# Low halves of some weight quads moved to GpSimd between the gathers, with the next pass's first couples and quads prepared ahead

A Trainium2 kernel in raw Bass, reviewed for correctness before it was run.

## The reference

~~~python
import numpy as np
import jax
import jax.numpy as jnp
def _softmax(x, axis=-1):
    return jax.nn.softmax(x, axis=axis)
def _gelu(x):
    return jax.nn.gelu(x, approximate=True)
def _silu(x):
    return jax.nn.silu(x)
def _sigmoid(x):
    return jax.nn.sigmoid(x)
def _layernorm(x, axis=-1, eps=1e-05):
    m = jnp.mean(x, axis=axis, keepdims=True)
    v = jnp.var(x, axis=axis, keepdims=True)
    return (x - m) / jnp.sqrt(v + eps)
def _scatter_add(tgt, idx, src, axis=0):
    return tgt.at[idx].add(src)
def _segment_sum(src, seg, n):
    return jax.ops.segment_sum(src, seg, n)
kernel_name = 'mk_dlrm_tower_d1_rec_r8_e760a1'
def setup_inputs(seed: int=0):
    np.random.seed(seed)
    _w = jnp.asarray
    def _rec_inputs():
        import jax
        import jax.numpy as jnp
        _tk = jax.random.key(seed)
        dense_ctx = jax.random.normal(jax.random.fold_in(_tk, 190), (1024, 16), jnp.float32)
        ids = jnp.stack([jax.random.randint(jax.random.fold_in(_tk, 200 + f), (1024,), 0, v, jnp.int32) for f, v in enumerate([1000, 1000, 1000, 12500, 125000, 1250, 1250, 1000, 1250, 1250, 1250, 12500, 1250, 125000, 12500, 12500, 12500, 1250, 1250, 1000, 1250, 12500, 1000, 1250, 1000, 1250, 12500, 125000, 1000, 1250, 1250, 1250])], axis=1)
        tbl_0 = 0.05 * jax.random.normal(jax.random.fold_in(_tk, 500 + 0), (1000, 64), jnp.float32)
        tbl_1 = 0.05 * jax.random.normal(jax.random.fold_in(_tk, 500 + 1), (1000, 64), jnp.float32)
        tbl_2 = 0.05 * jax.random.normal(jax.random.fold_in(_tk, 500 + 2), (1000, 64), jnp.float32)
        tbl_3 = 0.05 * jax.random.normal(jax.random.fold_in(_tk, 500 + 3), (12500, 64), jnp.float32)
        tbl_4 = 0.05 * jax.random.normal(jax.random.fold_in(_tk, 500 + 4), (125000, 64), jnp.float32)
        tbl_5 = 0.05 * jax.random.normal(jax.random.fold_in(_tk, 500 + 5), (1250, 64), jnp.float32)
        tbl_6 = 0.05 * jax.random.normal(jax.random.fold_in(_tk, 500 + 6), (1250, 64), jnp.float32)
        tbl_7 = 0.05 * jax.random.normal(jax.random.fold_in(_tk, 500 + 7), (1000, 64), jnp.float32)
        tbl_8 = 0.05 * jax.random.normal(jax.random.fold_in(_tk, 500 + 8), (1250, 64), jnp.float32)
        tbl_9 = 0.05 * jax.random.normal(jax.random.fold_in(_tk, 500 + 9), (1250, 64), jnp.float32)
        tbl_10 = 0.05 * jax.random.normal(jax.random.fold_in(_tk, 500 + 10), (1250, 64), jnp.float32)
        tbl_11 = 0.05 * jax.random.normal(jax.random.fold_in(_tk, 500 + 11), (12500, 64), jnp.float32)
        tbl_12 = 0.05 * jax.random.normal(jax.random.fold_in(_tk, 500 + 12), (1250, 64), jnp.float32)
        tbl_13 = 0.05 * jax.random.normal(jax.random.fold_in(_tk, 500 + 13), (125000, 64), jnp.float32)
        tbl_14 = 0.05 * jax.random.normal(jax.random.fold_in(_tk, 500 + 14), (12500, 64), jnp.float32)
        tbl_15 = 0.05 * jax.random.normal(jax.random.fold_in(_tk, 500 + 15), (12500, 64), jnp.float32)
        tbl_16 = 0.05 * jax.random.normal(jax.random.fold_in(_tk, 500 + 16), (12500, 64), jnp.float32)
        tbl_17 = 0.05 * jax.random.normal(jax.random.fold_in(_tk, 500 + 17), (1250, 64), jnp.float32)
        tbl_18 = 0.05 * jax.random.normal(jax.random.fold_in(_tk, 500 + 18), (1250, 64), jnp.float32)
        tbl_19 = 0.05 * jax.random.normal(jax.random.fold_in(_tk, 500 + 19), (1000, 64), jnp.float32)
        tbl_20 = 0.05 * jax.random.normal(jax.random.fold_in(_tk, 500 + 20), (1250, 64), jnp.float32)
        tbl_21 = 0.05 * jax.random.normal(jax.random.fold_in(_tk, 500 + 21), (12500, 64), jnp.float32)
        tbl_22 = 0.05 * jax.random.normal(jax.random.fold_in(_tk, 500 + 22), (1000, 64), jnp.float32)
        tbl_23 = 0.05 * jax.random.normal(jax.random.fold_in(_tk, 500 + 23), (1250, 64), jnp.float32)
        tbl_24 = 0.05 * jax.random.normal(jax.random.fold_in(_tk, 500 + 24), (1000, 64), jnp.float32)
        tbl_25 = 0.05 * jax.random.normal(jax.random.fold_in(_tk, 500 + 25), (1250, 64), jnp.float32)
        tbl_26 = 0.05 * jax.random.normal(jax.random.fold_in(_tk, 500 + 26), (12500, 64), jnp.float32)
        tbl_27 = 0.05 * jax.random.normal(jax.random.fold_in(_tk, 500 + 27), (125000, 64), jnp.float32)
        tbl_28 = 0.05 * jax.random.normal(jax.random.fold_in(_tk, 500 + 28), (1000, 64), jnp.float32)
        tbl_29 = 0.05 * jax.random.normal(jax.random.fold_in(_tk, 500 + 29), (1250, 64), jnp.float32)
        tbl_30 = 0.05 * jax.random.normal(jax.random.fold_in(_tk, 500 + 30), (1250, 64), jnp.float32)
        tbl_31 = 0.05 * jax.random.normal(jax.random.fold_in(_tk, 500 + 31), (1250, 64), jnp.float32)
        _rk = jax.random.fold_in(_tk, 7)
        W_top1 = 0.0441942 * jax.random.normal(jax.random.fold_in(_tk, 801), (512, 512), jnp.float32)
        W_top2 = 0.0441942 * jax.random.normal(jax.random.fold_in(_tk, 802), (512, 256), jnp.float32)
        W_top3 = 0.0625 * jax.random.normal(jax.random.fold_in(_tk, 803), (256, 1), jnp.float32)
        b_top1 = jnp.zeros((512,), jnp.float32)
        b_top2 = jnp.zeros((256,), jnp.float32)
        return (dense_ctx, ids, tbl_0, tbl_1, tbl_2, tbl_3, tbl_4, tbl_5, tbl_6, tbl_7, tbl_8, tbl_9, tbl_10, tbl_11, tbl_12, tbl_13, tbl_14, tbl_15, tbl_16, tbl_17, tbl_18, tbl_19, tbl_20, tbl_21, tbl_22, tbl_23, tbl_24, tbl_25, tbl_26, tbl_27, tbl_28, tbl_29, tbl_30, tbl_31, W_top1, b_top1, W_top2, b_top2, W_top3)
    dense_ctx, ids, tbl_0, tbl_1, tbl_2, tbl_3, tbl_4, tbl_5, tbl_6, tbl_7, tbl_8, tbl_9, tbl_10, tbl_11, tbl_12, tbl_13, tbl_14, tbl_15, tbl_16, tbl_17, tbl_18, tbl_19, tbl_20, tbl_21, tbl_22, tbl_23, tbl_24, tbl_25, tbl_26, tbl_27, tbl_28, tbl_29, tbl_30, tbl_31, W_top1, b_top1, W_top2, b_top2, W_top3 = _rec_inputs()
    def _L0_rec_setup():
        import jax, jax.numpy as jnp
        import numpy as np
        FIELDS = 32
        EMBED = 64
        BATCH = 1024
        PAIR = FIELDS * (FIELDS - 1) // 2
        def _pair_ids(fields):
            pairs = np.array([(i, j) for i in range(fields - 1) for j in range(i + 1, fields)], dtype=np.int32)
            return (jnp.asarray(pairs[:, 0]), jnp.asarray(pairs[:, 1]))
        key = jax.random.key(seed)
        k1, k2 = jax.random.split(key)
        inputs = jax.random.normal(k1, (BATCH, FIELDS, EMBED), dtype=jnp.float32)
        w = 0.05 * jax.random.normal(k2, (PAIR, EMBED, EMBED), dtype=jnp.float32)
        return {'inputs': inputs, 'w': w}
    _L0_rec_all = _L0_rec_setup()
    _L0_rec_in = {k: v for k, v in _L0_rec_all.items() if k in ('w',)}
    del _L0_rec_all
    return {'dense_ctx': dense_ctx, 'ids': ids, 'tbl_0': tbl_0, 'tbl_1': tbl_1, 'tbl_2': tbl_2, 'tbl_3': tbl_3, 'tbl_4': tbl_4, 'tbl_5': tbl_5, 'tbl_6': tbl_6, 'tbl_7': tbl_7, 'tbl_8': tbl_8, 'tbl_9': tbl_9, 'tbl_10': tbl_10, 'tbl_11': tbl_11, 'tbl_12': tbl_12, 'tbl_13': tbl_13, 'tbl_14': tbl_14, 'tbl_15': tbl_15, 'tbl_16': tbl_16, 'tbl_17': tbl_17, 'tbl_18': tbl_18, 'tbl_19': tbl_19, 'tbl_20': tbl_20, 'tbl_21': tbl_21, 'tbl_22': tbl_22, 'tbl_23': tbl_23, 'tbl_24': tbl_24, 'tbl_25': tbl_25, 'tbl_26': tbl_26, 'tbl_27': tbl_27, 'tbl_28': tbl_28, 'tbl_29': tbl_29, 'tbl_30': tbl_30, 'tbl_31': tbl_31, 'W_top1': W_top1, 'b_top1': b_top1, 'W_top2': W_top2, 'b_top2': b_top2, 'W_top3': W_top3, 'L0_rec_w': _L0_rec_in['w']}
def reference(dense_ctx, ids, tbl_0, tbl_1, tbl_2, tbl_3, tbl_4, tbl_5, tbl_6, tbl_7, tbl_8, tbl_9, tbl_10, tbl_11, tbl_12, tbl_13, tbl_14, tbl_15, tbl_16, tbl_17, tbl_18, tbl_19, tbl_20, tbl_21, tbl_22, tbl_23, tbl_24, tbl_25, tbl_26, tbl_27, tbl_28, tbl_29, tbl_30, tbl_31, W_top1, b_top1, W_top2, b_top2, W_top3, L0_rec_w):
    import jax
    import jax.numpy as jnp
    def _L0_rec_ref(inputs, w):
        import jax, jax.numpy as jnp
        import numpy as np
        FIELDS = 32
        EMBED = 64
        BATCH = 1024
        PAIR = FIELDS * (FIELDS - 1) // 2
        def _pair_ids(fields):
            pairs = np.array([(i, j) for i in range(fields - 1) for j in range(i + 1, fields)], dtype=np.int32)
            return (jnp.asarray(pairs[:, 0]), jnp.asarray(pairs[:, 1]))
        ids_x, ids_y = _pair_ids(FIELDS)
        p = inputs[:, ids_x, :]
        q = inputs[:, ids_y, :]
        pw = jnp.einsum('bpi,pij->bpj', p, w)
        out = jnp.einsum('bpj,bpj->bp', pw, q)
        return out
    e = jnp.stack([tbl_0[ids[:, 0]], tbl_1[ids[:, 1]], tbl_2[ids[:, 2]], tbl_3[ids[:, 3]], tbl_4[ids[:, 4]], tbl_5[ids[:, 5]], tbl_6[ids[:, 6]], tbl_7[ids[:, 7]], tbl_8[ids[:, 8]], tbl_9[ids[:, 9]], tbl_10[ids[:, 10]], tbl_11[ids[:, 11]], tbl_12[ids[:, 12]], tbl_13[ids[:, 13]], tbl_14[ids[:, 14]], tbl_15[ids[:, 15]], tbl_16[ids[:, 16]], tbl_17[ids[:, 17]], tbl_18[ids[:, 18]], tbl_19[ids[:, 19]], tbl_20[ids[:, 20]], tbl_21[ids[:, 21]], tbl_22[ids[:, 22]], tbl_23[ids[:, 23]], tbl_24[ids[:, 24]], tbl_25[ids[:, 25]], tbl_26[ids[:, 26]], tbl_27[ids[:, 27]], tbl_28[ids[:, 28]], tbl_29[ids[:, 29]], tbl_30[ids[:, 30]], tbl_31[ids[:, 31]]], axis=1)
    z = _L0_rec_ref(e, L0_rec_w)
    z = z.reshape(z.shape[0], -1)
    h = jnp.concatenate([z, dense_ctx], axis=1)
    h = jnp.maximum(h @ W_top1 + b_top1, 0.0)
    h = jnp.maximum(h @ W_top2 + b_top2, 0.0)
    y = h @ W_top3
    return y
_drawn_inputs = setup_inputs
def setup_inputs(seed=0):
    import zlib
    import numpy as np
    out = dict(_drawn_inputs(seed))
    spreads = {'b_top1': (0.0, 0.1), 'b_top2': (0.0, 0.1)}
    factors = {'tbl_0': 6.501,
     'tbl_1': 5.968,
     'tbl_2': 5.791,
     'tbl_3': 5.427,
     'tbl_4': 4.961,
     'tbl_5': 6.49,
     'tbl_6': 5.802,
     'tbl_7': 5.008,
     'tbl_8': 5.6,
     'tbl_9': 5.824,
     'tbl_10': 5.786,
     'tbl_11': 5.262,
     'tbl_12': 5.217,
     'tbl_13': 5.163,
     'tbl_14': 5.799,
     'tbl_15': 5.619,
     'tbl_16': 5.125,
     'tbl_17': 6.087,
     'tbl_18': 5.061,
     'tbl_19': 5.75,
     'tbl_20': 5.258,
     'tbl_21': 5.324,
     'tbl_22': 5.897,
     'tbl_23': 5.896,
     'tbl_24': 5.653,
     'tbl_25': 5.573,
     'tbl_26': 5.782,
     'tbl_27': 5.623,
     'tbl_28': 6.027,
     'tbl_29': 5.853,
     'tbl_30': 5.813,
     'tbl_31': 6.111}
    for name, (base, spread) in spreads.items():
        noise = np.random.default_rng([zlib.crc32(name.encode()), seed]).standard_normal(out[name].shape)
        drawn = base * np.exp(spread * noise) if base else spread * noise
        out[name] = jnp.asarray(drawn.astype(out[name].dtype))
    for name, factor in factors.items():
        out[name] = (out[name] * factor).astype(out[name].dtype)
    return out
~~~

## The kernel before

This version passed the check below.

~~~python
from contextlib import ExitStack
import concourse.bass as bass
from concourse import mybir
FIELDS, EMBED, BATCH, DENSE = 32, 64, 1024, 16
PAIRS = FIELDS * (FIELDS - 1) // 2
P = 128
COLS = 512
PASSES = BATCH // COLS
CHUNKS = COLS // P
COUPLES = FIELDS // 2
TILES = COUPLES * COUPLES
QUAD = 4
QUADS = TILES // QUAD
DUOS = TILES // 2
BLOCK = 16
BLOCKS = QUADS // BLOCK
H1, H2 = 512, 256
MLP_DUOS = 4
SLOTS = DUOS + MLP_DUOS
PS_BUFS = 3
W_RING = 4
S_RING = 4
Q_RING = 4
PROD_RING = 2
LOOKAHEAD = 2
def tile_of(t):
    j = int(t ** 0.5 + 1e-9)
    return t - j * j, j
def first_duo(j):
    return j * j // 2
def transpose_at(j):
    return max(0, first_duo(j) - LOOKAHEAD)
def nth(h, n, per_pass):
    return h * per_pass + (per_pass + n)
def build(nc, out, ids, tables, wtiles, wtop1, btop1, wtop2, btop2, wtop3, dense_rows, eye, ones):
    f32, f32r, i32 = mybir.dt.float32, mybir.dt.float32r, mybir.dt.int32
    u32 = mybir.dt.uint32
    ALU = mybir.AluOpType
    ACT = mybir.ActivationFunctionType
    ctx = ExitStack()
    with ctx:
        def sb(name, shape, dt=f32):
            return ctx.enter_context(nc.sbuf_tensor(name, shape, dt))
        def ps(name, shape):
            return ctx.enter_context(nc.psum_tensor(name, shape, f32))
        def sem(name):
            return ctx.enter_context(nc.semaphore(name))
        rows = sb("rows", [P, COUPLES, CHUNKS, 2 * EMBED])
        xs = sb("xs", [P, FIELDS, COLS], f32r)
        qs = sb("qs", [P, Q_RING, COLS])
        wraw = sb("wraw", [P, W_RING, QUAD * P])
        whigh = sb("whigh", [P, S_RING, QUAD * P], f32r)
        wlow = sb("wlow", [P, S_RING, QUAD * P], f32r)
        prod = sb("prod", [P, PROD_RING * QUAD, COLS])
        zs = sb("zs", [P, BLOCKS, COLS])
        h1s = sb("h1s", [P, H1 // P, COLS])
        h2s = sb("h2s", [P, H2 // P, COLS])
        ys = sb("ys", [1, BATCH])
        wt1 = sb("wt1", [P, BLOCKS, H1])
        wt2 = sb("wt2", [P, H1 // P, H2])
        wt3 = sb("wt3", [P, H2 // P])
        b1 = sb("b1", [P, H1 // P])
        b2 = sb("b2", [P, H2 // P])
        idx = sb("idx", [P, PASSES * COUPLES * CHUNKS * 2], i32)
        ident = sb("ident", [P, P])
        window = sb("window", [P, 62])
        pbuf = ps("pbuf", [P, 2 * PS_BUFS, COLS])
        zacc = ps("zacc", [P, COLS])
        tps = ps("tps", [P, COLS])
        ids_loaded = sem("ids_loaded")
        consts_loaded = sem("consts_loaded")
        mlp_loaded = sem("mlp_loaded")
        gathered = [sem(f"gathered{j}") for j in range(COUPLES)]
        raw_loaded = [sem(f"raw_loaded{s}") for s in range(W_RING)]
        transposed = sem("transposed")
        x_high = sem("x_high")
        x_ready = sem("x_ready")
        w_high = sem("w_high")
        w_ready = sem("w_ready")
        products = sem("products")
        drained = sem("drained")
        summed = sem("summed")
        z_ready = sem("z_ready")
        dense_loaded = sem("dense_loaded")
        y_stored = sem("y_stored")
        block = ctx.enter_context(nc.Block())
        @block.sync
        def _(sp):
            sp.dma_start(idx[:], ids).then_inc(ids_loaded, 16)
            sp.dma_start(ident[:], eye).then_inc(consts_loaded, 16)
            sp.dma_start(window[:], ones).then_inc(consts_loaded, 16)
            with sp.Fori(0, PASSES) as h:
                for q in range(QUADS):
                    slot = q % W_RING
                    sp.wait_ge(w_ready, nth(h, q - W_RING + 1, QUADS))
                    for half in range(2):
                        sp.dma_start(wraw[EMBED * half:EMBED * (half + 1), slot, :],
                                     wtiles[q]).then_inc(raw_loaded[slot], 16)
                    if q == 8:
                        sp.wait_ge(products, nth(h, DUOS + 2 - SLOTS, SLOTS))
                        sp.dma_start(zs[:], dense_rows[bass.ds(h, 1)].rearrange("o p b c -> (o p) b c")
                                     ).then_inc(dense_loaded, 16)
            sp.wait_ge(drained, SLOTS * (PASSES + 1))
            sp.dma_start(out, ys[:]).then_inc(y_stored, 16)
            sp.wait_ge(y_stored, 16)
        @block.gpsimd
        def _(pool):
            pool.wait_ge(ids_loaded, 16)
            for h in range(PASSES):
                for j in range(COUPLES):
                    pool.wait_ge(transposed, nth(h, j + 1 - COUPLES, COUPLES))
                    for c in range(CHUNKS):
                        for f in range(2):
                            n = ((h * COUPLES + j) * CHUNKS + c) * 2 + f
                            pool.indirect_dma_start(
                                rows[:, j, c, f * EMBED:(f + 1) * EMBED], None, tables[2 * j + f],
                                bass.IndirectOffsetOnAxis(ap=idx[:, n:n + 1].bitcast(u32), axis=0),
                            ).then_inc(gathered[j], 16)
        @block.scalar
        def _(act):
            act.dma_start(wt1[:], wtop1).then_inc(mlp_loaded, 16)
            act.dma_start(wt2[:], wtop2).then_inc(mlp_loaded, 16)
            act.dma_start(wt3[:], wtop3).then_inc(mlp_loaded, 16)
            act.dma_start(b1[:], btop1).then_inc(mlp_loaded, 16)
            act.dma_start(b2[:], btop2).then_inc(mlp_loaded, 16)
            act.sem_inc(w_high, QUADS)
            act.sem_inc(x_high, COUPLES)
            def high_halves_of_quad(h, q):
                slot = q % W_RING
                act.wait_ge(raw_loaded[slot], h * (32 * QUADS // W_RING) + 32 * (q // W_RING + 1))
                act.wait_ge(products, nth(h, before(2 * (q - S_RING) + 2), SLOTS))
                nc.scalar.activation(whigh[:, q % S_RING, :], wraw[:, slot, :], ACT.Copy).then_inc(w_high, 1)
            def before(n):
                return n if n > 0 else n - MLP_DUOS
            def high_halves_of_couple(h, j):
                act.wait_ge(transposed, nth(h, j + 1, COUPLES))
                if j >= Q_RING:
                    act.wait_ge(drained, nth(h, first_duo(j - Q_RING + 1) + 1, SLOTS))
                else:
                    act.wait_ge(drained, nth(h, 0, SLOTS))
                nc.scalar.activation(qs[:, j % Q_RING, :], tps[:], ACT.Copy)
                last = ((COUPLES - 1) ** 2 + min(2 * j + 1, 2 * COUPLES - 2)) // 2 + 1
                act.wait_ge(products, nth(h, last - SLOTS, SLOTS))
                for f in range(2):
                    a = EMBED * f
                    done = nc.scalar.activation(xs[a:a + EMBED, 2 * j + f, :], tps[a:a + EMBED, :], ACT.Copy)
                done.then_inc(x_high, 1)
            with act.Fori(0, PASSES) as h:
                for q in range(QUADS + S_RING):
                    for j in range(COUPLES):
                        if transpose_at(j) // 2 + S_RING == q:
                            high_halves_of_couple(h, j)
                    if q < QUADS:
                        high_halves_of_quad(h, q)
        @block.vector
        def _(dve):
            dve.sem_inc(x_ready, COUPLES)
            dve.sem_inc(w_ready, QUADS)
            dve.sem_inc(drained, SLOTS)
            dve.sem_inc(z_ready, BLOCKS)
            dve.wait_ge(mlp_loaded, 5 * 16)
            def low_halves_of_quad(h, q):
                dve.wait_ge(w_high, nth(h, q + 1, QUADS))
                nc.vector.tensor_tensor(wlow[:, q % S_RING, :], wraw[:, q % W_RING, :],
                                        whigh[:, q % S_RING, :].bitcast(f32), ALU.subtract).then_inc(w_ready, 1)
            def low_halves_of_couple(h, j):
                dve.wait_ge(x_high, nth(h, j + 1, COUPLES))
                for f in range(2):
                    a, b = EMBED * f, EMBED * (1 - f)
                    done = nc.vector.tensor_tensor(xs[b:b + EMBED, 2 * j + f, :], tps[a:a + EMBED, :],
                                                   xs[a:a + EMBED, 2 * j + f, :].bitcast(f32), ALU.subtract)
                done.then_inc(x_ready, 1)
            def multiply_duo(h, d):
                dve.wait_ge(products, nth(h, d + 1, SLOTS))
                dve.wait_ge(summed, nth(h, d // 2 + 1 - PROD_RING, QUADS))
                at, to = d % PS_BUFS * 2, d % (2 * PROD_RING) * 2
                ja, jb = tile_of(2 * d)[1] % Q_RING, tile_of(2 * d + 1)[1] % Q_RING
                if ja == jb:
                    q = qs[:, ja:ja + 1, :].to_broadcast([P, 2, COLS])
                    nc.vector.tensor_tensor(prod[:, to:to + 2, :], pbuf[:, at:at + 2, :], q,
                                            ALU.mult).then_inc(drained, 1)
                else:
                    nc.vector.tensor_tensor(prod[:, to, :], pbuf[:, at, :], qs[:, ja, :], ALU.mult)
                    nc.vector.tensor_tensor(prod[:, to + 1, :], pbuf[:, at + 1, :], qs[:, jb, :],
                                            ALU.mult).then_inc(drained, 1)
            def keep_block(h, b):
                dve.wait_ge(summed, nth(h, BLOCK * (b + 1), QUADS))
                if b == 0:
                    dve.wait_ge(dense_loaded, h * 16 + 16)
                nc.vector.tensor_tensor(zs[:, b, :], zacc[:], zs[:, b, :], ALU.add).then_inc(z_ready, 1)
            def relu_duo(h, n, to, bias):
                dve.wait_ge(products, nth(h, DUOS + n + 1, SLOTS))
                for m in range(2):
                    at = (DUOS + n) % PS_BUFS * 2 + m
                    done = nc.vector.tensor_scalar(to[:, m, :], pbuf[:, at, :], bias[:, m:m + 1], 0.0,
                                                   ALU.add, ALU.max)
                done.then_inc(drained, 1)
            with dve.Fori(0, PASSES) as h:
                for q in range(S_RING):
                    low_halves_of_quad(h, q)
                for d in range(DUOS):
                    for j in range(COUPLES):
                        if min(transpose_at(j) + 1, first_duo(j)) == d:
                            low_halves_of_couple(h, j)
                    multiply_duo(h, d)
                    q = d // 2
                    if d % 2 == 0 and q >= 1 and q + S_RING - 1 < QUADS:
                        low_halves_of_quad(h, q + S_RING - 1)
                    if d % 2 and q and q % BLOCK == 0:
                        keep_block(h, q // BLOCK - 1)
                keep_block(h, BLOCKS - 1)
                relu_duo(h, 0, h1s[:, 0:2, :], b1[:, 0:2])
                relu_duo(h, 1, h1s[:, 2:4, :], b1[:, 2:4])
                relu_duo(h, 2, h2s, b2)
                dve.wait_ge(products, nth(h, SLOTS, SLOTS))
                nc.vector.tensor_copy(ys[:, bass.ds(h * COLS, COLS)], pbuf[0:1, (SLOTS - 1) % PS_BUFS * 2, :]).then_inc(drained, 1)
        @block.tensor
        def _(pe):
            pe.sem_inc(transposed, COUPLES)
            pe.sem_inc(products, SLOTS)
            pe.sem_inc(summed, QUADS)
            pe.wait_ge(consts_loaded, 2 * 16)
            pe.wait_ge(mlp_loaded, 5 * 16)
            def transpose_couple(h, j):
                pe.wait_ge(gathered[j], (h + 1) * (16 * 2 * CHUNKS))
                pe.wait_ge(x_ready, nth(h, j, COUPLES))
                for c in range(CHUNKS):
                    done = nc.tensor.transpose(tps[:, c * P:(c + 1) * P], rows[:, j, c, :], ident[:])
                done.then_inc(transposed, 1)
            def products_of_duo(h, d):
                if d % 2 == 0:
                    pe.wait_ge(w_ready, nth(h, d // 2 + 1, QUADS))
                pe.wait_ge(drained, nth(h, d + 1 - PS_BUFS, SLOTS))
                for t in range(2 * d, 2 * d + 2):
                    i, j = tile_of(t)
                    if i == 2 * j:
                        pe.wait_ge(x_ready, nth(h, j + 1, COUPLES))
                    at = slice(t % QUAD * P, (t % QUAD + 1) * P)
                    to = pbuf[:, d % PS_BUFS * 2 + t % 2, :]
                    nc.tensor.matmul(to, whigh[:, t // QUAD % S_RING, at], xs[:, i, :], start=True, stop=False)
                    done = nc.tensor.matmul(to, wlow[:, t // QUAD % S_RING, at], xs[:, i, :],
                                            start=False, stop=True)
                done.then_inc(products, 1)
            def sum_quad(h, q):
                pe.wait_ge(drained, nth(h, 2 * q + 2, SLOTS))
                k = q % BLOCK
                if k == 0:
                    pe.wait_ge(z_ready, nth(h, q // BLOCK, BLOCKS))
                for g in range(QUAD):
                    done = nc.tensor.matmul(zacc[32 * g:32 * (g + 1), :], window[:, 30 - 2 * k:62 - 2 * k],
                                            prod[:, q % PROD_RING * QUAD + g, :],
                                            start=(k == 0), stop=(k == BLOCK - 1))
                done.then_inc(summed, 1)
            def layer(n, m, weights, inputs, kbs, first, last):
                for kb in kbs:
                    done = nc.tensor.matmul(pbuf[:, (DUOS + n) % PS_BUFS * 2 + m % 2, :],
                                            weights[:, kb, m * P:(m + 1) * P], inputs[:, kb, :],
                                            start=(kb == first), stop=(kb == last))
                return done
            with pe.Fori(0, PASSES) as h:
                for d in range(DUOS):
                    for j in range(COUPLES):
                        if transpose_at(j) == d:
                            transpose_couple(h, j)
                    products_of_duo(h, d)
                    if d % 2 and d > 1:
                        sum_quad(h, d // 2 - 1)
                last = BLOCKS - 1
                pe.wait_ge(drained, nth(h, DUOS + 1 - PS_BUFS, SLOTS))
                pe.wait_ge(z_ready, nth(h, last, BLOCKS))
                for m in range(2):
                    layer(0, m, wt1, zs, range(last), 0, last)
                sum_quad(h, QUADS - 1)
                pe.wait_ge(drained, nth(h, DUOS + 2 - PS_BUFS, SLOTS))
                for m in range(2, 4):
                    layer(1, m, wt1, zs, range(last), 0, last)
                pe.wait_ge(z_ready, nth(h, BLOCKS, BLOCKS))
                for n in range(2):
                    for m in range(2 * n, 2 * n + 2):
                        done = layer(n, m, wt1, zs, [last], 0, last)
                    done.then_inc(products, 1)
                pe.wait_ge(drained, nth(h, DUOS + 1, SLOTS))
                for m in range(2):
                    layer(2, m, wt2, h1s, [0, 1], 0, 3)
                pe.wait_ge(drained, nth(h, DUOS + 2, SLOTS))
                for m in range(2):
                    done = layer(2, m, wt2, h1s, [2, 3], 0, 3)
                done.then_inc(products, 1)
                pe.wait_ge(drained, nth(h, DUOS + 3, SLOTS))
                for kb in range(2):
                    done = nc.tensor.matmul(pbuf[0:1, (SLOTS - 1) % PS_BUFS * 2, :], wt3[:, kb:kb + 1],
                                            h2s[:, kb, :], start=(kb == 0), stop=(kb == 1))
                done.then_inc(products, 1)
def kernel(**inputs):
    import numpy as np
    import concourse.bacc as bacc
    from concourse import mybir as mb
    from concourse.bass_utils import run_bass_kernel_spmd
    w = np.asarray(inputs["L0_rec_w"])
    ids = np.asarray(inputs["ids"])
    dense = np.asarray(inputs["dense_ctx"])
    wtop1 = np.asarray(inputs["W_top1"])
    pair, n = {}, 0
    for i in range(FIELDS - 1):
        for j in range(i + 1, FIELDS):
            pair[i, j] = n
            n += 1
    wtiles = np.zeros((QUADS, EMBED, QUAD, 2, EMBED), np.float32)
    wt1 = np.zeros((P, BLOCKS, H1), np.float32)
    dense_rows = np.zeros((PASSES, P, BLOCKS, COLS), np.float32)
    for t in range(TILES):
        i, j = tile_of(t)
        q, g = t // QUAD, t % QUAD
        for s in range(2):
            row, b = 32 * g + 2 * (q % BLOCK) + s, q // BLOCK
            if 2 * j + s > i:
                wtiles[q, :, g, s] = w[pair[i, 2 * j + s]]
                wt1[row, b] = wtop1[pair[i, 2 * j + s]]
            else:
                wt1[row, b] = wtop1[PAIRS + j]
                for h in range(PASSES):
                    dense_rows[h, row, b] = dense[h * COLS:(h + 1) * COLS, j]
    window = np.zeros((P, 62), np.float32)
    window[:EMBED, 30] = 1
    window[EMBED:, 31] = 1
    arrays = {
        "ids_d": ids.reshape(PASSES, CHUNKS, P, COUPLES, 2).transpose(2, 0, 3, 1, 4).reshape(P, -1),
        "wtiles_d": wtiles.reshape(QUADS, EMBED, QUAD * P),
        "wtop1_d": wt1,
        "btop1_d": np.asarray(inputs["b_top1"]).reshape(H1 // P, P).T,
        "wtop2_d": np.asarray(inputs["W_top2"]).reshape(H1 // P, P, H2).transpose(1, 0, 2),
        "btop2_d": np.asarray(inputs["b_top2"]).reshape(H2 // P, P).T,
        "wtop3_d": np.asarray(inputs["W_top3"]).reshape(H2 // P, P).T,
        "dense_d": dense_rows,
        "eye_d": np.eye(P, dtype=np.float32),
        "window_d": window,
    }
    for f in range(FIELDS):
        arrays[f"tbl_{f}_d"] = np.asarray(inputs[f"tbl_{f}"])
    arrays = {k: np.ascontiguousarray(v) for k, v in arrays.items()}
    nc = bacc.Bacc("TRN2", target_bir_lowering=False, num_devices=1)
    ap = {k: nc.dram_tensor(k, v.shape, mb.dt.from_np(v.dtype), kind="ExternalInput").ap()
          for k, v in arrays.items()}
    out = nc.dram_tensor("y_d", (1, BATCH), mb.dt.float32, kind="ExternalOutput").ap()
    build(nc, out, ap["ids_d"], [ap[f"tbl_{f}_d"] for f in range(FIELDS)], ap["wtiles_d"], ap["wtop1_d"],
          ap["btop1_d"], ap["wtop2_d"], ap["btop2_d"], ap["wtop3_d"], ap["dense_d"], ap["eye_d"],
          ap["window_d"])
    r = run_bass_kernel_spmd(nc, [arrays], core_ids=[0])
    return r.results[0]["y_d"].reshape(BATCH, 1)
~~~

## The change

The change takes the subtraction that forms `wlow` off the Vector engine for every odd quad from 29 on and gives it to GpSimd, under its own semaphore `w_ready_pool`. GpSimd issues its embedding gathers in batches between those subtractions. The first four weight quads and the first two couples are prepared before the loop, and each pass prepares those of the next pass near its end, so that a pass starts without a bubble. The waits on the MLP weights move to just before their first use.

~~~diff
--- before.py
+++ after.py
@@ -22,15 +22,24 @@
 S_RING = 4
 Q_RING = 4
 PROD_RING = 2
 LOOKAHEAD = 2
+AHEAD = 2
+POOL_QUADS = [q for q in range(28, QUADS) if q % 2]
+GATHERS_BETWEEN = 4
+DVE_QUADS = QUADS - len(POOL_QUADS)
+POOL_FROM = 0.75
+POOL_NEXT = 80
 def tile_of(t):
     j = int(t ** 0.5 + 1e-9)
     return t - j * j, j
 def first_duo(j):
     return j * j // 2
-def transpose_at(j):
-    return max(0, first_duo(j) - LOOKAHEAD)
+def couples_at(d):
+    at = {j: max(0, first_duo(j) - LOOKAHEAD) for j in range(AHEAD, COUPLES)}
+    for n in range(AHEAD):
+        at[COUPLES + n] = DUOS - 4 * (AHEAD - n)
+    return [j for j in at if at[j] == d]
 def nth(h, n, per_pass):
     return h * per_pass + (per_pass + n)
 def build(nc, out, ids, tables, wtiles, wtop1, btop1, wtop2, btop2, wtop3, dense_rows, eye, ones):
     f32, f32r, i32 = mybir.dt.float32, mybir.dt.float32r, mybir.dt.int32
@@ -76,27 +85,39 @@
         x_high = sem("x_high")
         x_ready = sem("x_ready")
         w_high = sem("w_high")
         w_ready = sem("w_ready")
+        w_ready_pool = sem("w_ready_pool")
         products = sem("products")
         drained = sem("drained")
         summed = sem("summed")
         z_ready = sem("z_ready")
         dense_loaded = sem("dense_loaded")
         y_stored = sem("y_stored")
+        def wait_low(eng, h, q):
+            past, of = divmod(q, QUADS)
+            if of in POOL_QUADS:
+                eng.wait_ge(w_ready_pool, nth(h, past * len(POOL_QUADS) + POOL_QUADS.index(of) + 1,
+                                              len(POOL_QUADS)))
+            else:
+                n = sum(x not in POOL_QUADS for x in range(of + 1))
+                eng.wait_ge(w_ready, nth(h, past * DVE_QUADS + n, DVE_QUADS))
         block = ctx.enter_context(nc.Block())
         @block.sync
         def _(sp):
             sp.dma_start(idx[:], ids).then_inc(ids_loaded, 16)
+            def load_quad(q):
+                for half in range(2):
+                    sp.dma_start(wraw[EMBED * half:EMBED * (half + 1), q % W_RING, :],
+                                 wtiles[q % QUADS]).then_inc(raw_loaded[q % W_RING], 16)
+            for q in range(W_RING):
+                load_quad(q)
             sp.dma_start(ident[:], eye).then_inc(consts_loaded, 16)
             sp.dma_start(window[:], ones).then_inc(consts_loaded, 16)
             with sp.Fori(0, PASSES) as h:
-                for q in range(QUADS):
-                    slot = q % W_RING
-                    sp.wait_ge(w_ready, nth(h, q - W_RING + 1, QUADS))
-                    for half in range(2):
-                        sp.dma_start(wraw[EMBED * half:EMBED * (half + 1), slot, :],
-                                     wtiles[q]).then_inc(raw_loaded[slot], 16)
+                for q in range(W_RING, QUADS + W_RING):
+                    wait_low(sp, h, q - W_RING)
+                    load_quad(q)
                     if q == 8:
                         sp.wait_ge(products, nth(h, DUOS + 2 - SLOTS, SLOTS))
                         sp.dma_start(zs[:], dense_rows[bass.ds(h, 1)].rearrange("o p b c -> (o p) b c")
                                      ).then_inc(dense_loaded, 16)
@@ -104,19 +125,42 @@
             sp.dma_start(out, ys[:]).then_inc(y_stored, 16)
             sp.wait_ge(y_stored, 16)
         @block.gpsimd
         def _(pool):
+            pool.sem_inc(w_ready_pool, len(POOL_QUADS))
             pool.wait_ge(ids_loaded, 16)
+            def gather(h, j, c, f):
+                if h and not c and not f:
+                    pool.wait_ge(transposed, nth(h, j + 1 - COUPLES, COUPLES))
+                n = ((h * COUPLES + j) * CHUNKS + c) * 2 + f
+                pool.indirect_dma_start(
+                    rows[:, j, c, f * EMBED:(f + 1) * EMBED], None, tables[2 * j + f],
+                    bass.IndirectOffsetOnAxis(ap=idx[:, n:n + 1].bitcast(u32), axis=0),
+                ).then_inc(gathered[j], 16)
+            def low_halves_of_quad(h, q):
+                pool.wait_ge(w_high, nth(h, q + 1, QUADS))
+                nc.gpsimd.tensor_tensor(wlow[:, q % S_RING, :], wraw[:, q % W_RING, :],
+                                        whigh[:, q % S_RING, :].bitcast(f32), ALU.subtract
+                                        ).then_inc(w_ready_pool, 1)
+            left = [(h, j, c, f) for h in range(PASSES) for j in range(COUPLES)
+                    for c in range(CHUNKS) for f in range(2)]
+            first = int(len(left) // PASSES * POOL_FROM)
+            for g in left[:first]:
+                gather(*g)
+            left = left[first:]
             for h in range(PASSES):
-                for j in range(COUPLES):
-                    pool.wait_ge(transposed, nth(h, j + 1 - COUPLES, COUPLES))
-                    for c in range(CHUNKS):
-                        for f in range(2):
-                            n = ((h * COUPLES + j) * CHUNKS + c) * 2 + f
-                            pool.indirect_dma_start(
-                                rows[:, j, c, f * EMBED:(f + 1) * EMBED], None, tables[2 * j + f],
-                                bass.IndirectOffsetOnAxis(ap=idx[:, n:n + 1].bitcast(u32), axis=0),
-                            ).then_inc(gathered[j], 16)
+                for q in POOL_QUADS:
+                    low_halves_of_quad(h, q)
+                    for g in left[:GATHERS_BETWEEN]:
+                        gather(*g)
+                    left = left[GATHERS_BETWEEN:]
+                if h == 0:
+                    n = max(0, int(POOL_NEXT) - (2 * COUPLES * CHUNKS * 2 - len(left) - COUPLES * CHUNKS * 2))
+                    for g in left[:n]:
+                        gather(*g)
+                    left = left[n:]
+            for g in left:
+                gather(*g)
         @block.scalar
         def _(act):
             act.dma_start(wt1[:], wtop1).then_inc(mlp_loaded, 16)
             act.dma_start(wt2[:], wtop2).then_inc(mlp_loaded, 16)
@@ -124,52 +168,57 @@
             act.dma_start(b1[:], btop1).then_inc(mlp_loaded, 16)
             act.dma_start(b2[:], btop2).then_inc(mlp_loaded, 16)
             act.sem_inc(w_high, QUADS)
             act.sem_inc(x_high, COUPLES)
+            def duos_before(n):
+                return n if n > 0 else n - MLP_DUOS
             def high_halves_of_quad(h, q):
                 slot = q % W_RING
                 act.wait_ge(raw_loaded[slot], h * (32 * QUADS // W_RING) + 32 * (q // W_RING + 1))
-                act.wait_ge(products, nth(h, before(2 * (q - S_RING) + 2), SLOTS))
+                act.wait_ge(products, nth(h, duos_before(2 * (q - S_RING) + 2), SLOTS))
                 nc.scalar.activation(whigh[:, q % S_RING, :], wraw[:, slot, :], ACT.Copy).then_inc(w_high, 1)
-            def before(n):
-                return n if n > 0 else n - MLP_DUOS
             def high_halves_of_couple(h, j):
+                past, of = divmod(j, COUPLES)
                 act.wait_ge(transposed, nth(h, j + 1, COUPLES))
                 if j >= Q_RING:
                     act.wait_ge(drained, nth(h, first_duo(j - Q_RING + 1) + 1, SLOTS))
                 else:
                     act.wait_ge(drained, nth(h, 0, SLOTS))
                 nc.scalar.activation(qs[:, j % Q_RING, :], tps[:], ACT.Copy)
-                last = ((COUPLES - 1) ** 2 + min(2 * j + 1, 2 * COUPLES - 2)) // 2 + 1
-                act.wait_ge(products, nth(h, last - SLOTS, SLOTS))
+                last = ((COUPLES - 1) ** 2 + min(2 * of + 1, 2 * COUPLES - 2)) // 2 + 1
+                act.wait_ge(products, nth(h, last + (past - 1) * SLOTS, SLOTS))
                 for f in range(2):
                     a = EMBED * f
-                    done = nc.scalar.activation(xs[a:a + EMBED, 2 * j + f, :], tps[a:a + EMBED, :], ACT.Copy)
+                    done = nc.scalar.activation(xs[a:a + EMBED, 2 * of + f, :], tps[a:a + EMBED, :], ACT.Copy)
                 done.then_inc(x_high, 1)
+            for q in range(S_RING - 1):
+                high_halves_of_quad(0, q)
+            for j in range(AHEAD):
+                high_halves_of_couple(0, j)
+            high_halves_of_quad(0, S_RING - 1)
             with act.Fori(0, PASSES) as h:
-                for q in range(QUADS + S_RING):
-                    for j in range(COUPLES):
-                        if transpose_at(j) // 2 + S_RING == q:
+                for q in range(S_RING, QUADS + S_RING):
+                    for d in (2 * (q - S_RING), 2 * (q - S_RING) + 1):
+                        for j in couples_at(d):
                             high_halves_of_couple(h, j)
-                    if q < QUADS:
-                        high_halves_of_quad(h, q)
+                    high_halves_of_quad(h, q)
         @block.vector
         def _(dve):
             dve.sem_inc(x_ready, COUPLES)
-            dve.sem_inc(w_ready, QUADS)
+            dve.sem_inc(w_ready, DVE_QUADS)
             dve.sem_inc(drained, SLOTS)
             dve.sem_inc(z_ready, BLOCKS)
-            dve.wait_ge(mlp_loaded, 5 * 16)
             def low_halves_of_quad(h, q):
                 dve.wait_ge(w_high, nth(h, q + 1, QUADS))
                 nc.vector.tensor_tensor(wlow[:, q % S_RING, :], wraw[:, q % W_RING, :],
                                         whigh[:, q % S_RING, :].bitcast(f32), ALU.subtract).then_inc(w_ready, 1)
             def low_halves_of_couple(h, j):
                 dve.wait_ge(x_high, nth(h, j + 1, COUPLES))
                 for f in range(2):
                     a, b = EMBED * f, EMBED * (1 - f)
-                    done = nc.vector.tensor_tensor(xs[b:b + EMBED, 2 * j + f, :], tps[a:a + EMBED, :],
-                                                   xs[a:a + EMBED, 2 * j + f, :].bitcast(f32), ALU.subtract)
+                    i = (2 * j + f) % FIELDS
+                    done = nc.vector.tensor_tensor(xs[b:b + EMBED, i, :], tps[a:a + EMBED, :],
+                                                   xs[a:a + EMBED, i, :].bitcast(f32), ALU.subtract)
                 done.then_inc(x_ready, 1)
             def multiply_duo(h, d):
                 dve.wait_ge(products, nth(h, d + 1, SLOTS))
                 dve.wait_ge(summed, nth(h, d // 2 + 1 - PROD_RING, QUADS))
@@ -194,21 +243,25 @@
                     at = (DUOS + n) % PS_BUFS * 2 + m
                     done = nc.vector.tensor_scalar(to[:, m, :], pbuf[:, at, :], bias[:, m:m + 1], 0.0,
                                                    ALU.add, ALU.max)
                 done.then_inc(drained, 1)
+            low_halves_of_quad(0, 0)
+            for j in range(AHEAD):
+                low_halves_of_couple(0, j)
+            for q in range(1, S_RING):
+                low_halves_of_quad(0, q)
             with dve.Fori(0, PASSES) as h:
-                for q in range(S_RING):
-                    low_halves_of_quad(h, q)
                 for d in range(DUOS):
-                    for j in range(COUPLES):
-                        if min(transpose_at(j) + 1, first_duo(j)) == d:
-                            low_halves_of_couple(h, j)
+                    q = d // 2
+                    for j in couples_at(d - 1) + (couples_at(0) if d == 0 else []) if d != 1 else []:
+                        low_halves_of_couple(h, j)
                     multiply_duo(h, d)
-                    q = d // 2
-                    if d % 2 == 0 and q >= 1 and q + S_RING - 1 < QUADS:
+                    if d % 2 == 0 and q > 0 and (q + S_RING - 1) % QUADS not in POOL_QUADS:
                         low_halves_of_quad(h, q + S_RING - 1)
                     if d % 2 and q and q % BLOCK == 0:
                         keep_block(h, q // BLOCK - 1)
+                low_halves_of_quad(h, QUADS + S_RING - 1)
+                dve.wait_ge(mlp_loaded, 5 * 16)
                 keep_block(h, BLOCKS - 1)
                 relu_duo(h, 0, h1s[:, 0:2, :], b1[:, 0:2])
                 relu_duo(h, 1, h1s[:, 2:4, :], b1[:, 2:4])
                 relu_duo(h, 2, h2s, b2)
@@ -219,18 +272,22 @@
             pe.sem_inc(transposed, COUPLES)
             pe.sem_inc(products, SLOTS)
             pe.sem_inc(summed, QUADS)
             pe.wait_ge(consts_loaded, 2 * 16)
-            pe.wait_ge(mlp_loaded, 5 * 16)
             def transpose_couple(h, j):
-                pe.wait_ge(gathered[j], (h + 1) * (16 * 2 * CHUNKS))
+                gathers = 16 * 2 * CHUNKS
+                if j < COUPLES:
+                    pe.wait_ge(gathered[j], (h + 1) * gathers)
+                else:
+                    assert PASSES == 2
+                    pe.wait_ge(gathered[j % COUPLES], PASSES * gathers)
                 pe.wait_ge(x_ready, nth(h, j, COUPLES))
                 for c in range(CHUNKS):
-                    done = nc.tensor.transpose(tps[:, c * P:(c + 1) * P], rows[:, j, c, :], ident[:])
+                    done = nc.tensor.transpose(tps[:, c * P:(c + 1) * P], rows[:, j % COUPLES, c, :], ident[:])
                 done.then_inc(transposed, 1)
             def products_of_duo(h, d):
                 if d % 2 == 0:
-                    pe.wait_ge(w_ready, nth(h, d // 2 + 1, QUADS))
+                    wait_low(pe, h, d // 2)
                 pe.wait_ge(drained, nth(h, d + 1 - PS_BUFS, SLOTS))
                 for t in range(2 * d, 2 * d + 2):
                     i, j = tile_of(t)
                     if i == 2 * j:
@@ -256,19 +313,21 @@
                     done = nc.tensor.matmul(pbuf[:, (DUOS + n) % PS_BUFS * 2 + m % 2, :],
                                             weights[:, kb, m * P:(m + 1) * P], inputs[:, kb, :],
                                             start=(kb == first), stop=(kb == last))
                 return done
+            for j in range(AHEAD):
+                transpose_couple(0, j)
             with pe.Fori(0, PASSES) as h:
                 for d in range(DUOS):
-                    for j in range(COUPLES):
-                        if transpose_at(j) == d:
-                            transpose_couple(h, j)
+                    for j in couples_at(d):
+                        transpose_couple(h, j)
                     products_of_duo(h, d)
                     if d % 2 and d > 1:
                         sum_quad(h, d // 2 - 1)
                 last = BLOCKS - 1
                 pe.wait_ge(drained, nth(h, DUOS + 1 - PS_BUFS, SLOTS))
                 pe.wait_ge(z_ready, nth(h, last, BLOCKS))
+                pe.wait_ge(mlp_loaded, 5 * 16)
                 for m in range(2):
                     layer(0, m, wt1, zs, range(last), 0, last)
                 sum_quad(h, QUADS - 1)
                 pe.wait_ge(drained, nth(h, DUOS + 2 - PS_BUFS, SLOTS))
~~~

## The check

The check is the build for the chip, then a run in the instruction-level simulator with its race detector on. The run must end, and the outputs must be finite and agree with the reference within bounds. The ways it can end:

A. it passes
B. a data race: two accesses to the same memory (SBUF, PSUM or DRAM) that nothing orders, a PSUM bank conflict among them
C. a semaphore race: a wait that different increments can meet, or an increment or clear that is not ordered with a wait and can change what the wait sees
D. deadlock or hang: instructions wait on each other for ever, whether the build finds the cycle, the simulator stops, or the run times out
E. NaN or inf turns up in an output or on the way
F. wrong values: finite, but they differ from the reference by more than the check allows
G. a read of memory that was never written or still holds another tile's data, or an access out of bounds
H. the build refuses the kernel: no space, an operand or instruction that the hardware rules do not allow, or a check of the builder such as low-precision accumulation
I. the chip stops the program with an error

## The review, before the run

**Weight ring counts: safe.** `POOL_QUADS` is 29, 31, …, 63, which is 18 quads, so `DVE_QUADS` is 46. The Vector engine does quads 0–3 before its loop. Each pass then does quads 4–67 less the 18, which is 46 increments and matches `nth(h, past * DVE_QUADS + n, DVE_QUADS)`. `w_high` gains 4, then 64 per pass. Each `raw_loaded` slot gains 32, then 512 per pass, and the largest wait is 512 + 32·17 = 1056, the final count.

**`wraw`, `whigh`, `wlow` reuse: safe.** SP reloads a slot after `wait_low(sp, h, q - W_RING)`, which follows both readers. ACT overwrites `whigh` after the products of quad q-4. Either writer of `wlow` waits on `w_high`, so a change of writer from Vector to GpSimd in a slot is ordered through PE and ACT.

**Couples 16 and 17: safe.** They are transposed at d = 120 and 124. Their `qs` slots 0 and 1 last served couples 12 and 13, covered by the `drained` waits of 85 and 99 duos. Fields 0–3 of `xs` are last read by duos 112–114, covered by `last` = 114 and 115. `tps` is held by `x_ready`. In the second pass they repeat the same rows, which is harmless.

**`rows` and `gathered`: ordering safe.** A second-pass gather waits for the first-pass transpose of its couple.

**MLP weights, `zs`, `zacc`, `pbuf`: safe.** `mlp_loaded` is still waited on before the first use of `b1` and `wt1`. The other waits are unchanged.

**Build and numerics.** The GpSimd subtract reads and writes SBUF only, with the operands the Vector engine used. Its float32r output is a small doubt.

**GpSimd program order: the place to trust least.** A gather queued behind `low_halves_of_quad` cannot issue until that quad's `w_high` arrives. The gathers must therefore run far enough ahead of PE.

First pass: `first` = 96 gathers, couples 0–11, go out freely. Couple 12, needed at d = 70, follows quads 29 and 31. Quad 31's high half needs only duo 55. Couples 13–15 and the next pass's couples 0 and 1 also arrive in time.

Second pass: 18 · 4 = 72 gathers were issued in the first loop, so `len(left)` is 160 − 72 = 88, and 40 second-pass gathers are already out. Then `n` = 80 − (256 − 88 − 128) = 40. In all 80 second-pass gathers are out, at 8 per couple, so exactly couples 0–9. The next instruction on GpSimd is `low_halves_of_quad(1, 29)`; the gathers of couple 10 stand behind it and behind quad 31.

PE transposes couple 10 at d = `first_duo(10) - LOOKAHEAD` = 48, and waits there for `gathered[10]` ≥ 256. The semaphore holds 128.

GpSimd waits for `w_high` ≥ 64 + 64 + 30 = 158. ACT has finished quad 27 of this pass, so the count is 64 + 4 + 64 + 24 = 156.

ACT at q = 28 first runs `high_halves_of_couple(1, 10)`, which waits for `transposed` ≥ 43. The count is 16 + 2 + 16 + 8 = 42, and the missing increment is PE's transpose of couple 10. Even without that step, quad 29 needs `products` ≥ 264 + 52 = 316, while PE stopped at 264 + 48 = 312.

So PE waits for GpSimd's gather, GpSimd for ACT's high half, and ACT for PE's transpose. No other engine can supply any of the three increments. The Vector engine stops on `products` ≥ 313 and SP on a low half behind it. With 88 early gathers couple 10 would have been in time, and couple 11 (d = 58) would follow quads 29 and 31 safely.

No race or bad read was found on the way to this point in the second pass.

Chances: A 3%, B 2%, C 1%, D 90%, E 0.5%, F 1%, G 0.5%, H 1.5%, I 0.5%.

Forecast: D.

## The result

The version deadlocked.

~~~text
DeadlockException: Deadlock detected!
simulate(): machine quiescent with 6 timeline(s) still parked — deadlock:
  core 0 I-1082: parked on SemWait { wait: SyncWait { sync_type: semaphore, id: 126, ant_name: Some("w_high"), wait_mode: sem_ge_imm, wait_value: Some(158), wait_reg: None }, receive_overhead_ns: 35 }
  core 0 I-1085: parked on DeviceAcquire { device: Engine { engine: Pool, component: WAIT_STAGE }, role: OTHER, parts: DeviceParts { mask: 65535, mode: 0 } }
  core 0 I-1541: parked on SemWait { wait: SyncWait { sync_type: semaphore, id: 123, ant_name: Some("transposed"), wait_mode: sem_ge_reg, wait_value: None, wait_reg: Some("Activation_tmp_1537") }, receive_overhead_ns: 4 }
  core 0 I-218: parked on SemWait { wait: SyncWait { sync_type: semaphore, id: 127, ant_name: Some("w_ready"), wait_mode: sem_ge_reg, wait_value: None, wait_reg: Some("SP_tmp_215") }, receive_overhead_ns: 0 }
  core 0 I-2279: parked on SemWait { wait: SyncWait { sync_type: semaphore, id: 129, ant_name: Some("products"), wait_mode: sem_ge_reg, wait_value: None, wait_reg: Some("DVE_tmp_2276") }, receive_overhead_ns: 11 }
  core 0 I-3524: parked on SemWait { wait: SyncWait { sync_type: semaphore, id: 113, ant_name: Some("gathered10"), wait_mode: sem_ge_reg, wait_value: None, wait_reg: Some("PE_tmp_2906") }, receive_overhead_ns: 12 }
  Core 0: PE waits for PL, PL waits for ACT, ACT waits for PE.
  The program has branches, so an instruction said to be still to come may never run.
  Core 0: PE is stuck at I-3524 (RegisterAlu, just before kernel.py:285): gathered10 (Sem113) is 128 and must be >= 256. PL I-1086 (DMACopy, kernel.py:135) would add 16, but comes 2 instructions after I-1082, where PL is stuck; 7 more instructions would add to it.
  Core 0: PL is stuck at I-1082 (TensorTensor, kernel.py:141): w_high (Sem126) is 156 and must be >= 158. ACT I-1329 (Activation, kernel.py:178) adds 1 on each pass of its loop, and ACT is stuck in that loop at I-1541; 63 more instructions would add to it.
  Core 0: ACT is stuck at I-1541 (RegisterAlu, just before kernel.py:186): transposed (Sem123) is 42 and must be >= 43. PE I-2917 (Matmult, kernel.py:285) adds 1 on each pass of its loop, and PE is stuck in that loop at I-3524; 15 more instructions would add to it.
  Core 0: DVE is stuck at I-2279 (EventSemaphore, just before kernel.py:229): products (Sem129) is 312 and must be >= 313. PE I-2934 (Matmult, kernel.py:298) adds 1 on each pass of its loop, and PE is stuck in that loop at I-3524; 131 more instructions would add to it.
[cut]
~~~

## The repair

A later version passed the same check. Against the failing version:

~~~diff
--- before.py
+++ after.py
@@ -27,8 +27,8 @@
 POOL_QUADS = [q for q in range(28, QUADS) if q % 2]
 GATHERS_BETWEEN = 4
 DVE_QUADS = QUADS - len(POOL_QUADS)
-POOL_FROM = 0.75
-POOL_NEXT = 80
+POOL_FROM = 0.8125
+POOL_NEXT = 112
 def tile_of(t):
     j = int(t ** 0.5 + 1e-9)
     return t - j * j, j
~~~

## Why

The fault is on GpSimd, in how the gathers of the second pass share program order with the low halves of quads. It comes from `POOL_NEXT = 80` together with the loop that runs `low_halves_of_quad(h, q)` before each `for g in left[:GATHERS_BETWEEN]`.

**What GpSimd has issued when the second pass begins.** There are 8 gathers per couple and 128 per pass. `first` is 96, so 160 are left. The first trip of the Python loop over `h` issues 18 · 4 = 72, leaving 88; 40 second-pass gathers are then out. `n` is 80 − (256 − 88 − 128) = 40, which makes 80 second-pass gathers, exactly couples 0–9. GpSimd's next work is `low_halves_of_quad(1, 29)`. Four gathers of couple 10 follow it, then quad 31, then the other four.

**Code order on each engine in the second pass.**
- PE at `d` = 48 runs `transpose_couple(1, 10)` before `products_of_duo(1, 48)`. It waits for `gathered[10]` ≥ 256; the message gives 128.
- GpSimd has quad 29's subtraction before couple 10's gathers. It waits for `w_high` ≥ 64 + 64 + 30 = 158; the message gives 156, the count after ACT's quad 27.
- ACT at `q` = 28 runs `high_halves_of_couple(1, 10)` before the high halves of quads 28 and 29. It waits for `transposed` ≥ 16 + 16 + 11 = 43; the message gives 42, the count after couple 9.

PE therefore waits for a gather that stands behind GpSimd's subtraction. GpSimd waits for a high half that stands behind ACT's couple 10. ACT waits for the transpose that PE has not issued. This is the tool's "PE waits for PL, PL waits for ACT, ACT waits for PE."

The Vector engine and SP are only caught behind the cycle. The Vector engine needs `products` ≥ 132 + 132 + 49 = 313, which is PE's duo 48. SP waits on `w_ready`; counted from the code, that is the low half of quad 27, which the Vector engine issues only after `multiply_duo(1, 48)`.

The first pass escapes because its 96 free gathers cover couples 0–11. Couple 12 is needed at `d` = 70 and stands behind quad 31, whose high half needs only 56 duos.

**The repair.** `POOL_NEXT = 112` cures the fault. With both new constants `first` is 104, 80 are left after the first trip, and `n` is 112 − 48 = 64. Couples 0–13 of the second pass are then issued before `low_halves_of_quad(1, 29)`. Only couples 14 and 15 stay behind quads 29–35. They are transposed at `d` = 96 and 110, while quad 35's high half needs 64 duos. The circular order is gone, and no wait was loosened.

`POOL_FROM = 0.8125` does not remove this cycle. `n` subtracts whatever second-pass gathers are already out, so with `POOL_NEXT` at 80 the total stays 80. Its effect is to issue couple 12 of the first pass before quad 29. Neither constant was run alone.

By count, `POOL_NEXT = 88` would be the smallest cure (not run). Couple 10 is then out early, and couple 11, at `d` = 58, follows quad 31, which needs 56 duos. A value of 84 would leave half of couple 10 behind quad 29, which needs 52 duos while PE stops at 48.

The message does not say what I-1085 is; it is parked on GpSimd's wait stage. The explanation does not depend on it.

## On a chip

A chip should hang as well, because the cycle lies in the program order and semaphore counts of the code, and nothing outside it raises the missing increments. The Trainium skill's page "Debugging Trainium Hangs" names an unsatisfiable set of semaphore waits as a cause of kernel hangs; no chip run is shown.

## The review in hindsight

The review was right, in letter, place and trip. The deciding step was to turn the gather schedule into numbers for the second pass: "exactly couples 0–9", followed by "the gathers of couple 10 stand behind it and behind quad 31". It then set that order beside PE's `d` = 48 and ACT's `q` = 28.

The values it predicted are those in the message: `gathered10` 128 of 256, `w_high` 156 of 158, `transposed` 42 of 43, and the Vector engine waiting for `products` ≥ 313. It also treated the two passes separately, which mattered because the first pass is safe under the same loop.

The margin it gave, 88 early gathers, agrees with the count above, though no run shows that value. The repair's 112 is beyond it. No real flaw is seen.

## What to carry to other kernels

When compute that waits on another engine is put between DMA issues on one queue, each later DMA inherits that wait. For each such DMA, find which step its consumer has reached when it needs the data, and which step the compute ahead of it needs; the second must come earlier.

Count this for every pass separately. The same loop of transfers and compute can be safe in the first pass and close a cycle in the second, where a different count of transfers has gone out early.
